# A change to a kernel

A Trainium2 kernel in raw Bass. Each change is traced through the code before it is run; then its result is given, and at the end why.

## The inputs

From the reference program:

~~~python
kernel_name = 'mk_gnn_resnorm_d1_gnn_r8_9c3e14'
_drawn_inputs = setup_inputs
def setup_inputs(seed: int=0):
    np.random.seed(seed)
    _w = jnp.asarray
    def _rec_inputs():
        import jax
        import jax.numpy as jnp
        _gk = jax.random.key(seed)
        x = -0.0008691 + 1 * jax.random.normal(jax.random.fold_in(_gk, 1), (6250, 128), jnp.float32)
        _s = jax.random.randint(jax.random.fold_in(_gk, 2), (100000,), 0, 6250, jnp.int32)
        _d = jax.random.randint(jax.random.fold_in(_gk, 3), (100000,), 0, 6250, jnp.int32)
        _loop = jnp.arange(6250, dtype=jnp.int32)
        src = jnp.concatenate([_s, _d, _loop])
        dst = jnp.concatenate([_d, _s, _loop])
        _o = jnp.argsort(dst, stable=True)
        src = src[_o]
        dst = dst[_o]
        edge_attr_128 = -8.513e-05 + 0.999844 * jax.random.normal(jax.random.fold_in(_gk, 12), (206250, 128), jnp.float32)
        return (x, src, dst, edge_attr_128)
    x, src, dst, edge_attr_128 = _rec_inputs()
    def _L0_gnn_setup():
        import jax, jax.numpy as jnp
        import numpy as np
        N_NODES = 1250
        N_EDGES = 80000
        D = 128
        key = jax.random.key(seed)
        ks = jax.random.split(key, 10)
        sc = 1.0 / np.sqrt(D)
        return {'node_features': jax.random.normal(ks[0], (N_NODES, D), jnp.float32), 'edge_features': jax.random.normal(ks[1], (N_EDGES, D), jnp.float32), 'src': jax.random.randint(ks[2], (N_EDGES,), 0, N_NODES), 'dst': jax.random.randint(ks[3], (N_EDGES,), 0, N_NODES), 'W_node': jax.random.normal(ks[4], (D, D), jnp.float32) * sc, 'b_node': jnp.zeros((D,), jnp.float32), 'W_edge': jax.random.normal(ks[5], (D, D), jnp.float32) * sc, 'b_edge': jnp.zeros((D,), jnp.float32), 'W_msg': jax.random.normal(ks[6], (D, D), jnp.float32) * sc, 'b_msg': jnp.zeros((D,), jnp.float32)}
    _L0_gnn_all = _L0_gnn_setup()
    _L0_gnn_in = {k: v for k, v in _L0_gnn_all.items() if k in ('W_node', 'b_node', 'W_edge', 'b_edge', 'W_msg', 'b_msg')}
    del _L0_gnn_all
    return {'x': x, 'src': src, 'dst': dst, 'edge_attr_128': edge_attr_128, 'L0_gnn_W_node': _L0_gnn_in['W_node'], 'L0_gnn_b_node': _L0_gnn_in['b_node'], 'L0_gnn_W_edge': _L0_gnn_in['W_edge'], 'L0_gnn_b_edge': _L0_gnn_in['b_edge'], 'L0_gnn_W_msg': _L0_gnn_in['W_msg'], 'L0_gnn_b_msg': _L0_gnn_in['b_msg']}
def setup_inputs(seed=0):
    import zlib
    import numpy as np
    out = dict(_drawn_inputs(seed))
    spreads = {'L0_gnn_b_node': (0.0, 0.1), 'L0_gnn_b_edge': (0.0, 0.1), 'L0_gnn_b_msg': (0.0, 0.1)}
    factors = {}
    for name, (base, spread) in spreads.items():
        noise = np.random.default_rng([zlib.crc32(name.encode()), seed]).standard_normal(out[name].shape)
        drawn = base * np.exp(spread * noise) if base else spread * noise
        out[name] = jnp.asarray(drawn.astype(out[name].dtype))
    for name, factor in factors.items():
        out[name] = (out[name] * factor).astype(out[name].dtype)
    return out
~~~

## The kernel

This version passes the check below. Parts that the changes do not touch are left out, as marked.

~~~python
from contextlib import ExitStack
import concourse.bass as bass
from concourse import mybir
ALU = mybir.AluOpType
ACT = mybir.ActivationFunctionType
AX = mybir.AxisListType
F32 = mybir.dt.float32
BF16 = mybir.dt.bfloat16
I32 = mybir.dt.int32
P = 128
D = 128
EPS = 1e-5
SUP = 2048
Q = 4
J = 4
QE = SUP // Q
TILES = Q * J
W = 32
WE = 125
PB = 125
NB = 250
BATCH = 25
SEGS = 5
FILL = 5
FILLS = 5
ROUND_FILLS = SEGS * FILLS
G0 = 7
FIRST = 27
LEAD = 5
EDGE_SLOTS = 3
ONEHOT_SLOTS = 3
COUNT_BANKS = 3
GX = 3
XBLOCKS = 13
X_COLS = 2000
X_LONG = 950
BLOCK = 128
JOBS = 2
NEAR = 3
NEAR_L = 275
FAR = 1.0e5
FB = 1024
def gnn_layer(nc, x, src, dst, edge_attr, w_node, b_node, w_edge, b_edge, w_msg, b_msg, out):
    N = x.shape[0]
    E = edge_attr.shape[0]
    NS = -(-E // SUP)
    FULL = NS - 1
    REPEATED = SUP - (E - FULL * SUP)
    GROUPS = N // NB
    ROUNDS = GROUPS - GX
    B_ROUNDS = GROUPS - G0
    XB = -(-N // P)
    KEYS = 2 * XB
    KPAD = -(-KEYS // 4) * 4
    CHUNKS = N // PB
    N0 = G0 * NB
    SE_COLS = NS * 64 - 80
    NEAR_HIGH = (36, 188)
    JOB_K = (30, 14)
    JOB_N = (N0 + NEAR * NB, 0)
    JOB_L = (1375, 750)
    JOB_DVE = (13, 4)
    JOB_ROWS = (B_ROUNDS - NEAR, G0 - GX)
    JOB_ROUND = (NEAR, B_ROUNDS)
    LOWEST = ((33, -220), (30, -60))
    HIGHEST = ((33, 358), (36, 188))
    SCRATCH, SCRATCH_SAFE = 4800, 51
    TAIL = E - JOB_K[0] * 33 - 175
    PARTS = 3 * XB
# ... lines 70 to 73 left out
    SLOTS = LEAD + ROUNDS * SEGS
    SLOTS_B, SLOTS_A, DEGREES = 9, 17, 13
    group_of = [G0 + m if m < B_ROUNDS else GX + m - B_ROUNDS for m in range(ROUNDS)]
    XSEG = 3
    x_round = [6 + k + (k >= XBLOCKS // 2) for k in range(XBLOCKS)]
    x_slot = [LEAD + SEGS * m + XSEG for m in x_round]
    ordered = [FIRST + i if FIRST + i < NS else FIRST + i - NS + XBLOCKS for i in range(NS - XBLOCKS)]
    PAIRS = -(-(NS - XBLOCKS - LEAD) // 2)
    sup_of, blocks_at, ordered_by, items_by, item_of = [], [], [0], [0], []
    for u in range(SLOTS):
        m, s = divmod(u - LEAD, SEGS)
        pairs = -(-PAIRS * (2 * m + (s >= 2) + (s >= 4)) // (2 * ROUNDS))
        due = u + 1 if u < LEAD else min(NS - XBLOCKS, LEAD + 2 * pairs)
        blocks_at.append(list(range(len(sup_of), len(sup_of) + due - ordered_by[-1])))
        sup_of += ordered[ordered_by[-1]:due]
        item_of += [(t, None) for t in blocks_at[u]]
        ordered_by.append(due)
        if u in x_slot:
            assert not blocks_at[u]
            k = x_slot.index(u)
            blocks_at[u].append(len(sup_of))
            item_of += [(len(sup_of), None), (len(sup_of), k)]
            sup_of.append(k)
        items_by.append(len(item_of))
    ITEMS = len(item_of)
    items_at = [range(items_by[u], items_by[u + 1]) for u in range(SLOTS)]
    first_item = [min(v for v in range(ITEMS) if item_of[v][0] == t) for t in range(NS)]
    last_item = [max(v for v in range(ITEMS) if item_of[v][0] == t) for t in range(NS)]
    slot_of = [next(u for u in range(SLOTS) if t in blocks_at[u]) for t in range(NS)]
    assert x_round[-1] < B_ROUNDS + 2 and sorted(sup_of) == list(range(NS)) and max(len(ts) for ts in blocks_at) <= 2 and ITEMS == NS + XBLOCKS
    X_DONE = [5, 9, 13]
    finishes = [(LEAD + SEGS * (m + 2) + (3 if m == 0 else 0) if m < ROUNDS - 2 else SLOTS, m, None) for m in range(ROUNDS)]
    for i in range(GX):
        u = x_slot[X_DONE[i] - 1] + SEGS
        finishes.append((u if u not in x_slot else u - SEGS + 3, None, i))
    finishes.sort(key=lambda f: f[0])
    finish_slot = [f[0] for f in finishes]
    finish_of = {m: n for n, (u, m, i) in enumerate(finishes) if m is not None}
    finished = [i if m is None else group_of[m] for u, m, i in finishes]
    finish_at = {u: n for n, u in enumerate(finish_slot) if u < SLOTS}
    assert not any(blocks_at[u] for u in finish_at) and len(finish_at) == GROUPS - 2
    ZERO_FIN = 1 + max(n for n, g in enumerate(finished) if g * NB < X_COLS + X_LONG and (g + 1) * NB > X_COLS)
    ZERO_X = finish_slot[ZERO_FIN - 1] + 1
    assert ZERO_X < x_slot[0] and X_COLS >= N0 + P and (GX - 1) * NB + 322 + P <= X_LONG
    LIMIT_B = (37.6, 3.75)
    LIMIT_A = (5.3, 4.0)
    LIMIT_X = (3.0, 2.0)
    for u, m, i in finishes:
        done = FIRST + ordered_by[u]
        if m is None:
            assert LIMIT_X[0] + LIMIT_X[1] * (2 * i + 1) <= X_DONE[i]
        elif m < B_ROUNDS:
            assert LIMIT_B[0] + LIMIT_B[1] * m <= done or done >= NS, m
        else:
            assert done == NS + FIRST - XBLOCKS or LIMIT_A[0] + LIMIT_A[1] * group_of[m] <= done - NS + XBLOCKS, (m, done)
    x_fill = []
    for k in range(XBLOCKS):
        room = (x_round[k] - x_round[k - 1] if k > 0 else 2) * ROUND_FILLS
        x_fill.append([x_round[k] * ROUND_FILLS + XSEG * FILLS - room + 2 + (room - 6) * i // (TILES - 1) for i in range(TILES)])
    pool_loads = sorted([(ROUND_FILLS * (m - 3) + 10, 0, m) for m in range(NEAR, ROUNDS)] + [(x_fill[k][i], 1, k * TILES + i) for k in range(XBLOCKS) for i in range(TILES)])
    with ExitStack() as ctx:
        def sb(name, shape, dt=F32):
            return ctx.enter_context(nc.sbuf_tensor(name, shape, dt))
        def psum(name):
            return ctx.enter_context(nc.psum_tensor(name, [P, 512], F32))
        def sem(name):
            return ctx.enter_context(nc.semaphore(name))
        starts_dram = nc.dram_tensor("starts_dram", [N + 1], F32).ap()
        sums_e = sb("sums_e", [P, SE_COLS])
        group_x = sb("group_x", [P, 2, NB])
        x_hi = sb("x_hi", [P, XB, D], BF16)
        x_rest = sb("x_rest", [P, XB, D])
        SECOND = -(-N // 16) * 16
        region = sb("region", [P, 2 * SECOND])
        counts = [region[:, k * SECOND:k * SECOND + XB * NB // 2].bitcast(BF16).rearrange("p (b n) -> p b n", b=XB) for k in range(2)]
        place_at = [0, SECOND]
        def early(half, n, dt=F32):
            at = place_at[half]
            place_at[half] += n
            assert place_at[half] <= (half + 1) * SECOND
            piece = region[:, at:at + n]
            return piece.bitcast(dt) if dt != F32 else piece
        win_near = [early(1 if r == 2 else 0, NEAR_L, I32) for r in range(NEAR)]
        penalty = early(0, 1024)
        before_words = [early(0, TILES * PB // 2, BF16) for k in range(NEAR)]
        dst_nat = early(1, SUP, I32)
        rel_nat = early(1, SUP // 2, BF16)
        win_b = sums_e[:, SCRATCH:SCRATCH + JOB_L[0]].bitcast(I32)
        before_words += [early(1, TILES * PB // 2, BF16)] * JOBS
        weights = early(1, 3 * D).rearrange("p (n d) -> p n d", n=3)
        unsorted = early(1, SUP // 2, BF16)
        JUNK = 290
        x_gathered = sb("x_gathered", [P, TILES, D])
        spare = x_gathered[:, :, :].rearrange("p t d -> p (t d)")
        win_a = spare[:, 4 * JUNK:4 * JUNK + JOB_L[1]].bitcast(I32)
        x_index = sb("x_index", [P, XBLOCKS, TILES], I32)
        base_x = sb("base_x", [1, XBLOCKS], I32)
        win_of = (win_b, win_a)
        rows_words = sb("rows_words", [64, 1010])
        edges = sb("edges", [P, EDGE_SLOTS, TILES, D])
        onehot = sb("onehot", [P, ONEHOT_SLOTS, TILES, W])
        win_sb = sb("win_sb", [P, 2, D])
        place = sb("place", [P, 2, P])
        row_hot = sb("row_hot", [P, 2, BATCH, P], BF16)
        key_hot = sb("key_hot", [P, 2, BATCH, KPAD], BF16)
        row4 = sb("row4", [P, 2, PB, 4], BF16)
        key4 = sb("key4", [P, 2, PB, 4], BF16)
        rel_col = sb("rel_col", [P, TILES, NS], BF16)
        base_int = sb("base_int", [1, NS], I32)
        pos = sb("pos", [P, NS])
        before_hot = [words.rearrange("p (j n) -> p j n", j=TILES) for words in before_words]
        act_junk = [spare[:, k * JUNK:(k + 1) * JUNK].bitcast(BF16) for k in range(2)]
        dve_junk = [spare[:, (2 + k) * JUNK:(3 + k) * JUNK].bitcast(BF16) for k in range(2)]
        is_last = sb("is_last", [P, 1])
        first_f = sb("first_f", [P, Q])
        last_f = sb("last_f", [P, 1])
        base_nat = sb("base_nat", [P, 1])
        qoff = sb("qoff", [P, Q])
        block_first = sb("block_first", [P, TILES])
        lent = sb("lent", [P, 4 * P])
        words = early(0, NEAR * P)
# ... lines 195 to 214 left out
        edge_total = sb("edge_total", [1, 1])
        group_rows = [rows_words[0:JOB_ROWS[k], k * (NB + 2):k * (NB + 2) + NB + 1] for k in range(JOBS)]
        chunk_rows = rows_words[0:CHUNKS, JOBS * (NB + 2):JOBS * (NB + 2) + PB + 1]
        deg_rows = rows_words[0:CHUNKS, JOBS * (NB + 2) + PB + 1:JOBS * (NB + 2) + 2 * PB + 1]
        limit_x = sb("limit_x", [2 * GX, 1])
        limit = [sb(f"limit{k}", [JOB_ROWS[k], 1]) for k in range(JOBS)]
# ... lines 221 to 266 left out
        fb_deg = region[:, SECOND:SECOND + N]
        fb_edges = edges[:, 0, 0:8, :]
        fb_gathered = edges[:, 1, 0:8, :]
        fb_line = edges[:, 1, 8:10, :].rearrange("p t d -> p (t d)")
        fb_hot = edges[:, 2, :, :].rearrange("p t d -> p (t d)")[:, 0:8 * NB].rearrange("p (j n) -> p j n", j=8)
        fb_dst = sb("fb_dst", [P, 8], I32)
        fb_src = sb("fb_src", [P, 8], I32)
# ... lines 274 to 281 left out
        FIN = 256
# ... lines 283 to 314 left out
        deg_turned = sem("deg_turned")
        deg_copied = sem("deg_copied")
        wm_turned = sem("wm_turned")
        wm_ready = sem("wm_ready")
        weights_mm = sem("weights_mm")
        weights_ready = sem("weights_ready")
        early_done = sem("early_done")
        src_index_ready = sem("src_index_ready")
        x_hi_ready = sem("x_hi_ready")
        x_rest_ready = sem("x_rest_ready")
        x_ready = sem("x_ready")
        dve_chain = sem("dve_chain")
        edge_in = [sem(f"edge_in{k}") for k in range(EDGE_SLOTS)]
        onehot_ready = sem("onehot_ready")
        place_ready = sem("place_ready")
        l1_done = sem("l1_done")
        win_copied = sem("win_copied")
        l2_done = sem("l2_done")
        added = sem("added")
        passed = sem("passed")
        x_index_in = sem("x_index_in")
        rows_in = sem("rows_in")
        win_in = [sem(f"win_in{k}") for k in range(3)]
        key_step = sem("key_step")
        keys_ready = sem("keys_ready")
        keys_turned = sem("keys_turned")
        keys_spread = sem("keys_spread")
        hots_ready = sem("hots_ready")
        bank_filled = sem("bank_filled")
        bank_moved = sem("bank_moved")
        x_mm = sem("x_mm")
        x_taken = sem("x_taken")
        resid_in = [sem(f"resid_in{k}") for k in range(2)]
        fin_mm = sem("fin_mm")
        msg_added = sem("msg_added")
        biased = sem("biased")
        stats_done = sem("stats_done")
        var_ready = sem("var_ready")
        std_ready = sem("std_ready")
        rstd_ready = sem("rstd_ready")
        shift_ready = sem("shift_ready")
        y_ready = sem("y_ready")
        out_done = [sem(f"out_done{k}") for k in range(2)]
        viol_ready = sem("viol_ready")
        viol_summed = sem("viol_summed")
        flag_ready = sem("flag_ready")
# ... lines 361 to 377 left out
        fb_out = sem("fb_out")
        edge_rows = [edge_attr[s * SUP:(s + 1) * SUP, :] if s < FULL else edge_attr[E - SUP:E, :] for s in range(NS)]
        x_groups = x.rearrange("(g h p) d -> g p h d", h=2, p=PB)
        out_groups = out.rearrange("(g h p) d -> g p h d", h=2, p=PB)
        x_bf = x_rest[:, :, :].rearrange("p b d -> p (b d)").bitcast(BF16).rearrange("p (b d h) -> p b d h", d=D, h=2)
        FBFULL = E // FB
        FBN = FBFULL + 1
        FBREP = FB - (E - FBFULL * FB)
        def halves(words):
            both = words.bitcast(BF16).rearrange("p (n h) -> p n h", h=2)
            return both[:, :, 0], both[:, :, 1]
        def window(k, i):
            return max(0, LOWEST[k][0] * i + LOWEST[k][1]), HIGHEST[k][0] * i + HIGHEST[k][1]
        block = ctx.enter_context(nc.Block())
        @block.sync
        def _(sp):
            sp.wait_ge(tail_set, 1)
            sp.dma_start(win_b[PB - 1:PB, 0:E - TAIL], dst[TAIL:E].rearrange("(a b) -> a b", a=1)).then_inc(tail_in, 16)
            def load_edges(t):
                if t >= EDGE_SLOTS:
                    sp.wait_ge(l1_done, first_item[t - EDGE_SLOTS] + 1)
                sp.dma_start(edges[:, t % EDGE_SLOTS, :, :].rearrange("p (q j) d -> p q (j d)", q=Q),
                             edge_rows[sup_of[t]].rearrange("(q p j) d -> p q (j d)", q=Q, j=J)).then_inc(edge_in[t % EDGE_SLOTS], 16)
            def load_small():
                for k, a in enumerate((w_node, w_edge, w_msg)):
                    sp.dma_start(weights[:, k, :], a).then_inc(small_in, 16)
                for k, a in enumerate((b_node, b_edge)):
                    sp.dma_start(bias_col[:, k:k + 1], a.rearrange("(d a) -> d a", a=1)).then_inc(small_in, 16)
                sp.dma_start(bias_m[:, :], b_msg.rearrange("(a d) -> a d", a=1)).then_inc(small_in, 16)
            def load_x(i):
                whole, half = N // P, 21
                if i == 0:
                    sp.dma_start(x_rest[:, 0:half, :], x[0:half * P, :].rearrange("(b p) d -> p b d", p=P)).then_inc(x_in[0], 16)
                else:
                    sp.wait_ge(x_zeroed, 1)
                    sp.dma_start(x_rest[:, half:whole, :], x[half * P:whole * P, :].rearrange("(b p) d -> p b d", p=P)).then_inc(x_in[1], 16)
                    sp.dma_start(x_rest[0:N - whole * P, whole, :], x[whole * P:N, :]).then_inc(x_in[1], 16)
            def load_resid(n):
                if n >= 2:
                    sp.wait_ge(msg_added, 2 * (n - 1))
                sp.dma_start(resid[:, n % 2, :, :], x_groups[finished[n]]).then_inc(resid_in[n % 2], 16)
            def store(n):
                sp.wait_ge(y_ready, 2 * (n + 1))
                sp.dma_start(out_groups[finished[n]], y[:, n % 2, :, :]).then_inc(out_done[n % 2], 16)
            loaded, stored = 0, 0
            sp.wait_ge(dst_in, 48)
            for t in range(NS):
# ... lines 425 to 429 left out
                if t == 3:
                    load_small()
                if LEAD <= t < LEAD + XBLOCKS:
                    k = t - LEAD
                    with nc.allow_non_contiguous_dma(reason="four sources a piece"):
                        sp.dma_start(x_index[:, k, :].rearrange("p (q j) -> p q j", q=Q),
                                     src[k * SUP:(k + 1) * SUP].rearrange("(q p j) -> p q j", q=Q, j=J)).then_inc(x_index_in, 16)
                while loaded < GROUPS and finish_slot[loaded] <= slot_of[t]:
# ... lines 438 to 456 left out
                def fb_load(c, edge_part, dst_part, src_part):
                    sp.wait_ge(fb_chunk_done, c + 1)
                    sp.dma_start(fb_edges, edge_part).then_inc(fb_edge_in, 16)
                    sp.dma_start(fb_dst[:, :], dst_part).then_inc(fb_col_in, 16)
                    sp.dma_start(fb_src[:, :], src_part).then_inc(fb_col_in, 16)
# ... lines 462 to 473 left out
        def _(pool):
# ... lines 475 to 488 left out
            def pass_waits():
                pool.sem_inc(passed, 1)
            def load_job(k):
                pool.wait_ge(job_ready[k], 1)
                pass_waits()
                n = PB - 1 if k == 0 else PB
                pool.indirect_dma_start(out=win_of[k][0:n, :], out_offset=None, in_=dst.rearrange("(r e) -> r e", e=JOB_L[k]),
                                        in_offset=bass.IndirectOffsetOnAxis(ap=job_idx[k][0:n, 0:1], axis=1)).then_inc(job_win_in[k], 16)
            def load_near(r):
                pool.wait_ge(near_ready[r], 1)
                pass_waits()
                pool.indirect_dma_start(out=win_near[r][0:PB, :], out_offset=None, in_=dst.rearrange("(r e) -> r e", e=NEAR_L),
                                        in_offset=bass.IndirectOffsetOnAxis(ap=near_idx[r][0:PB, 0:1], axis=1)).then_inc(near_in[r], 16)
            def load_window(m):
                pool.wait_ge(src_index_ready, m + 1 if m < NEAR else NEAR + sum(1 for r in JOB_ROUND if m >= r))
                if m >= 3:
                    pool.wait_ge(keys_ready, m - 2)
                pass_waits()
                pool.indirect_dma_start(out=win_src[:, m % 3, :], out_offset=None, in_=src.rearrange("(r e) -> r e", e=WE),
                                        in_offset=bass.IndirectOffsetOnAxis(ap=clipped_int[:, m:m + 1], axis=1)).then_inc(win_in[m % 3], 16)
            def split_rest(i):
                words = x_rest[:, i * 7:(i + 1) * 7, :].rearrange("p b d -> p (b d)")
                pool.wait_ge(x_hi_ready, i + 1)
                pool.tensor_tensor(words, words, x_hi[:, i * 7:(i + 1) * 7, :].rearrange("p b d -> p (b d)"), ALU.subtract).then_inc(x_rest_ready, 1)
            def split_low(i):
                words = x_rest[:, i * 7:(i + 1) * 7, :].rearrange("p b d -> p (b d)")
                pool.wait_ge(x_rest_ready, i + 1)
                lower, upper = halves(words)
                pool.tensor_tensor(lower, words, upper, ALU.subtract).then_inc(x_ready, 1)
            load_near(0)
            split_rest(0)
            split_rest(1)
            load_window(0)
            load_near(1)
            for i in range(2, 5):
                split_rest(i)
            load_window(1)
            load_near(2)
            for i in range(5, 7):
                split_rest(i)
            load_job(0)
            for i in range(3):
                split_low(i)
            load_window(2)
            load_job(1)
            for i in range(3, 7):
                split_low(i)
            def load_rows(k, i):
                if i == 0:
                    pool.wait_ge(x_index_in, 16 * XBLOCKS)
                    pool.wait_ge(src_index_ready, NEAR + JOBS)
                    if k > 0:
                        pool.wait_ge(l1_done, last_item[sup_of.index(k - 1)] + 1)
                pool.wait_ge(bank_filled, x_fill[k][i])
                pass_waits()
                pool.indirect_dma_start(out=x_gathered[:, i, :], out_offset=None, in_=x[:, :],
                                        in_offset=bass.IndirectOffsetOnAxis(ap=x_index[:, k, i:i + 1], axis=0)).then_inc(rows_in, 16)
            for fill, kind, at in pool_loads:
                if kind == 0:
                    load_window(at)
                else:
                    load_rows(at // TILES, at % TILES)
            pool.wait_ge(flag_ready, 1)
            flag = pool.value_load(flag_int[0:1, 0:1], min_val=0, max_val=1)
            with pool.If(flag > 0):
                with pool.Fori(0, FBN) as c:
                    pool.wait_ge(fb_chunk_done, c + 1)
                    pool.wait_ge(fb_col_in, (c + 1) * 32)
                    pass_waits()
                    for j in range(8):
                        pool.indirect_dma_start(out=fb_gathered[:, j, :], out_offset=None, in_=x[:, :],
                                                in_offset=bass.IndirectOffsetOnAxis(ap=fb_src[:, j:j + 1], axis=0)).then_inc(fb_x_in, 16)
        @block.tensor
        def _(pe):
            def count_blocks(k):
                pe.wait_ge(before_ready, k + 1)
                for j in range(TILES):
                    mm = pe.matmul(x_ps[0][0:PB, k:k + 1], before_hot[k][0:NS, j, :], ones_bf[0:NS, 0:1], start=(j == 0), stop=(j == TILES - 1))
                mm.then_inc(counted, 1)
            count_blocks(0)
# ... lines 569 to 571 left out
                turned = count_ps[q // 2][:, :].bitcast(BF16).rearrange("p (t c) -> p t c", t=8)
                for j in range(J):
                    mm = pe.transpose(turned[:, (q % 2) * J + j, 0:NS], rel_nat[0:NS, q * QE + j:(q + 1) * QE:J], ident_bf[0:NS, 0:NS])
            mm.then_inc(rel_turned, 1)
            pe.wait_ge(pos_ready, 1)
            pe.transpose(misc_ps[:, 0:NS], pos_nat[0:NS, :, :].rearrange("p q w -> p (q w)"), ident[0:NS, 0:NS])
            pe.transpose(misc_ps[0:1, 128:128 + NS], base_nat[0:NS, 0:1], ident[0:NS, 0:NS])
            pe.transpose(misc_ps[0:1, 256:256 + NS], last_f[0:NS, 0:1], ident[0:NS, 0:NS])
            pe.transpose(misc_ps[0:1, 384:384 + NS], first_f[0:NS, 0:1], ident[0:NS, 0:NS]).then_inc(pos_turned, 1)
            pe.wait_ge(count_taken, 1)
            count_blocks(1)
            def sum_windows(v):
                t, k = item_of[v]
                hot, bank = onehot[:, t % ONEHOT_SLOTS, :, :], win_ps[v % 2]
                pe.wait_ge(onehot_ready, t + 1)
                if v >= 2:
                    pe.wait_ge(win_copied, v - 1)
                    pe.wait_ge(added, v - 1)
                if k is None:
                    pe.wait_ge(edge_in[t % EDGE_SLOTS], 16 * (t // EDGE_SLOTS + 1))
                else:
                    pe.wait_ge(rows_in, 16 * TILES * (k + 1))
                for j in range(J):
                    for q in range(Q):
                        rows = edges[:, t % EDGE_SLOTS, q * J + j, :] if k is None else x_gathered[:, q * J + j, :]
                        mm = pe.matmul(bank[q * W:(q + 1) * W, 0:D], hot[:, q * J + j, :], rows, start=(j == 0), stop=(j == J - 1))
                mm.then_inc(l1_done, 1)
            def place_windows(v):
                t, k = item_of[v]
                pe.wait_ge(win_copied, v + 1)
                pe.wait_ge(place_ready, t + 1)
                pe.matmul(l2_ps[v % 2], win_sb[:, v % 2, :], place[:, t % 2, :], start=True, stop=True).then_inc(l2_done, 1)
            def turn_weights():
                pe.wait_ge(small_in, 96)
                pe.wait_ge(count_taken, NEAR + JOBS)
                pe.transpose(x_ps[0][:, 0:D], weights[:, 2, :], ident[:, :]).then_inc(wm_turned, 1)
            def make_weights():
                pe.wait_ge(wm_ready, 1)
                for k in range(2):
                    pe.matmul(x_ps[0][:, k * D:(k + 1) * D], weights[:, k, :], wm_t, start=True, stop=True)
                pe.matmul(x_ps[0][0:PB, 2 * D:3 * D], bias_rep[:, 0:PB], wm_t, start=True, stop=False)
                pe.matmul(x_ps[0][0:PB, 2 * D:3 * D], ones[0:1, 0:PB], bias_m[:, :], start=False, stop=True).then_inc(weights_mm, 1)
            def turn_slots(k):
                rows = JOB_ROWS[k]
                pe.wait_ge(group_rows_in[k], 32)
                to = misc_ps[:, P:2 * P]
                free_misc()
                misc_slots[0] = NEAR + k + 1
                for i in range(3):
                    mm = pe.transpose(to[0:PB, i * rows:(i + 1) * rows], group_rows[k][:, i:i + NB - 1:2], ident[0:rows, 0:rows])
                mm.then_inc(slots_turned, 1)
            def turn_degrees():
                pe.wait_ge(deg_ready, 1)
                free_misc()
                pe.transpose(misc_ps[0:PB, P:P + CHUNKS], deg_rows[:, :], ident[0:CHUNKS, 0:CHUNKS]).then_inc(deg_turned, 1)
                misc_degrees[0] = 1
            def free_misc():
                if ends[0] > 0:
                    pe.wait_ge(msg_added, 2 * ends[0])
                if turns[0] > 0:
                    pe.wait_ge(keys_spread, turns[0])
                if misc_slots[0] > 0:
                    pe.wait_ge(src_index_ready, misc_slots[0])
                if misc_degrees[0] > 0:
                    pe.wait_ge(deg_copied, 1)
            misc_slots, misc_degrees = [0], [0]
            turns, ends = [0], [0]
            def turn_keys(m):
                pe.wait_ge(keys_ready, m + 1)
                free_misc()
                pe.transpose(turned_keys[0:WE, 0:PB], row_bf[:, :], ident_bf[0:PB, 0:PB])
                pe.transpose(turned_keys[0:WE, P:P + PB], key_bf[:, :], ident_bf[0:PB, 0:PB]).then_inc(keys_turned, 1)
                turns[0] += 1
            def count_fill(g, f):
                if f == 0:
                    pe.wait_ge(hots_ready, g + 1)
                fill = g * FILLS + f
                if fill >= COUNT_BANKS:
                    pe.wait_ge(bank_moved, fill - COUNT_BANKS + 1)
                for k in range(FILL):
                    mm = pe.matmul(count_ps[fill % COUNT_BANKS][:, k * KEYS:(k + 1) * KEYS], row_hot[0:WE, g % 2, f * FILL + k, :],
                                   key_hot[0:WE, g % 2, f * FILL + k, 0:KEYS], start=True, stop=True)
                mm.then_inc(bank_filled, 1)
            def apply_counts(m, piece, pieces):
                if piece == 0:
                    pe.wait_ge(bank_moved, (m + 1) * ROUND_FILLS)
                    if m == 0:
                        pe.wait_ge(x_ready, 7)
# ... lines 660 to 662 left out
                for n in range(PARTS * piece // pieces, PARTS * (piece + 1) // pieces):
                    b, part = n // 3, n % 3
                    rows = x_hi[:, b, :] if part == 0 else x_bf[:, b, :, 1 if part == 1 else 0]
                    mm = pe.matmul(x_ps[m % 2][:, 0:NB], rows, counts[m % 2][:, b, :], start=(n == 0), stop=(n == PARTS - 1))
                if piece == pieces - 1:
                    mm.then_inc(x_mm, 1)
            def finish_group(n):
                u, m, i = finishes[n]
                first = finished[n] * NB
                pe.wait_ge(added, items_by[u])
                if m is not None:
                    pe.wait_ge(x_taken, m + 1)
                    x_sums = group_x[:, m % 2, :]
                else:
                    x_sums = sums_e[:, X_COLS + i * NB:X_COLS + (i + 1) * NB]
                free_misc()
# ... lines 679 to 685 left out
            for u in range(SLOTS):
# ... lines 687 to 698 left out
                m, s = divmod(g, SEGS)
                for f in range(FILLS):
                    count_fill(g, f)
                    if m > 0:
                        apply_counts(m - 1, s * FILLS + f, ROUND_FILLS)
                    for v in items_at[u] if f == 1 else []:
                        place_windows(v)
                    if f == 2 and s == 3 and m + 1 < ROUNDS:
# ... lines 707 to 720 left out
                    if f == 1 and g == DEGREES:
                        turn_degrees()
            pe.wait_ge(viol_ready, 1)
            pe.wait_ge(added, ITEMS)
            pe.matmul(l2_ps[0][0:1, 0:24], ones[:, 0:1], viol[:, :], start=True, stop=True).then_inc(viol_summed, 1)
# ... lines 726 to 731 left out
            with pe.If(flag > 0):
                with pe.Fori(0, FBN) as c:
                    with pe.Fori(0, GROUPS) as g:
# ... lines 735 to 737 left out
                        for bank, rows_of in ((win_ps[0], fb_edges), (win_ps[1], fb_gathered), (x_ps[1], None)):
                            for j in range(8):
                                stationary = rows_of[:, j, :] if rows_of is not None else ones[:, :]
                                mm = pe.matmul(bank[:, 0:NB], stationary, fb_hot[:, j, :], start=(j == 0), stop=(j == 7))
                        mm.then_inc(fb_mm, 1)
# ... lines 743 to 754 left out
        def _(dve):
            steps = [0]
            def link(ins):
                steps[0] += 1
                ins.then_inc(dve_chain, 1)
                dve.wait_ge(dve_chain, steps[0])
            key_steps, ends, nodes = [0], [0], [0]
            def make_onehot(t):
                if t >= ONEHOT_SLOTS:
                    dve.wait_ge(l1_done, last_item[t - ONEHOT_SLOTS] + 1)
                dve.tensor_tensor(onehot[:, t % ONEHOT_SLOTS, :, :], iota_bf[:, 0:W].rearrange("p (a w) -> p a w", a=1).to_broadcast([P, TILES, W]),
                                  rel_col[:, :, sup_of[t]:sup_of[t] + 1].to_broadcast([P, TILES, W]), ALU.is_equal).then_inc(onehot_ready, 1)
            def make_place(t):
                if t >= 2:
                    dve.wait_ge(l2_done, last_item[t - 2] + 1)
                dve.tensor_scalar(place[:, t % 2, :], iota_f[:, :], pos[:, sup_of[t]:sup_of[t] + 1], None, ALU.is_equal).then_inc(place_ready, 1)
            def add_sums(v):
                t, k = item_of[v]
                if k is None:
                    at = dve.value_load(base_int[0:1, sup_of[t]:sup_of[t] + 1], min_val=0, max_val=SE_COLS - P)
                else:
                    at = dve.value_load(base_x[0:1, k:k + 1], min_val=X_COLS, max_val=X_COLS + X_LONG - P)
                dve.wait_ge(l2_done, v + 1)
                if v > 0:
                    dve.wait_ge(added, v)
                if v == 0:
                    dve.wait_ge(zeroed, 1)
                elif t == sup_of.index(SCRATCH_SAFE):
                    dve.wait_ge(zeroed, 2)
                elif k == 0:
                    dve.wait_ge(zeroed, 3)
                to = sums_e[:, bass.ds(at, P)]
                dve.tensor_tensor(to, to, l2_ps[v % 2], ALU.add).then_inc(added, 1)
            def make_hots(g):
# ... lines 789 to 791 left out
                if g >= 2:
                    dve.wait_ge(bank_filled, (g - 1) * FILLS)
                for hot, four, width in ((row_hot, row4, P), (key_hot, key4, KPAD)):
                    shape = [WE, BATCH, width // 4, 4]
# ... lines 796 to 800 left out
            def key_link(ins, count=1):
                key_steps[0] += 1
                ins.then_inc(key_step, 1)
# ... lines 804 to 823 left out
            def add_message(n):
                g, k = finished[n], n % 2
                dve.wait_ge(fin_mm, n + 1)
                dve.wait_ge(resid_in[k], 16 * (n // 2 + 1))
                if n >= 2:
                    dve.wait_ge(out_done[k], 16 * (n // 2))
                for h in range(2):
                    dve.scalar_tensor_tensor(y[:, k, h, :], misc_ps[0:PB, FIN + h * D:FIN + (h + 1) * D], recip[:, 2 * g + h:2 * g + h + 1],
                                             resid[:, k, h, :], ALU.mult, ALU.add).then_inc(msg_added, 1)
            def add_bias(n):
                g, k = finished[n], n % 2
                dve.wait_ge(msg_added, 2 * (n + 1))
                for h in range(2):
                    dve.scalar_tensor_tensor(y[:, k, h, :], bias_row[:, :], has_edge[:, 2 * g + h:2 * g + h + 1], y[:, k, h, :],
                                             ALU.mult, ALU.add).then_inc(biased, 1)
            def take_stats(n):
                k = n % 2
                dve.wait_ge(biased, 2 * (n + 1))
                for h in range(2):
                    dve.bn_stats(stats[:, k, h, :], y[:, k, h, :]).then_inc(stats_done, 1)
            def take_variance(n):
                k = n % 2
                dve.wait_ge(stats_done, 2 * (n + 1))
                if n >= 2:
                    dve.wait_ge(y_ready, 2 * (n - 1))
                for h in range(2):
                    dve.bn_aggr(mean_var[:, k, h, :], stats[:, k, h, :]).then_inc(var_ready, 1)
            def make_scale(n):
                k = n % 2
                dve.wait_ge(std_ready, n + 1)
                dve.reciprocal(rstd[:, k, :], stddev[:, k, :]).then_inc(rstd_ready, 1)
                dve.wait_ge(rstd_ready, n + 1)
                dve.scalar_tensor_tensor(shift[:, k, :], mean_var[:, k, :, 0], -1.0, rstd[:, k, :], ALU.mult, ALU.mult).then_inc(shift_ready, 1)
            def block_counts(k):
                shape = [NS, TILES, PB]
                dve.tensor_tensor(before_hot[k][0:NS, :, :], block_first[0:NS, :].rearrange("p (j a) -> p j a", a=1).to_broadcast(shape),
                                  before_node[k][0:NS, :].rearrange("p (a n) -> p a n", a=1).to_broadcast(shape), ALU.is_lt).then_inc(before_ready, 1)
            def begin_near(r):
                dve.wait_ge(counted, r + 1)
                link(dve.tensor_scalar(near_base[r][:, 0:1], x_ps[0][0:PB, r:r + 1], float(BLOCK), -float(BLOCK), ALU.mult, ALU.add))
                dve.sem_inc(count_taken, 1)
                link(dve.tensor_scalar(near_base[r][:, 1:2], near_base[r][:, 0:1], 0.0, float(E - NEAR_L), ALU.max, ALU.min))
                dve.tensor_copy(near_idx[r][:, :], near_base[r][:, 1:2]).then_inc(near_ready[r], 1)
            def begin_job(k):
                dve.wait_ge(counted, NEAR + k + 1)
                link(dve.tensor_scalar(job_base[k][:, 0:1], x_ps[0][0:PB, NEAR + k:NEAR + k + 1], float(BLOCK), -float(BLOCK), ALU.mult, ALU.add))
                dve.sem_inc(count_taken, 1)
                link(dve.tensor_scalar(job_base[k][:, 1:2], job_base[k][:, 0:1], 0.0, float(E - JOB_L[k]), ALU.max, ALU.min))
                dve.tensor_copy(job_idx[k][:, :], job_base[k][:, 1:2]).then_inc(job_ready[k], 1)
                if k == 0:
                    link(dve.tensor_scalar(job_base[k][:, 1:2], job_base[k][:, 1:2], tail_cols[0:PB, 0:1], tail_cols[0:PB, 1:2], ALU.mult, ALU.add))
            def count_nodes(k, i0, i1):
                if i0 == 0:
                    dve.wait_ge(job_win_in[k], 16)
                    if k == 0:
                        dve.wait_ge(tail_in, 16)
                for i in range(i0, i1):
                    lo, hi = window(k, i)
                    nodes[0] += 1
                    if nodes[0] > 2:
                        dve.wait_ge(node_counted, nodes[0] - 2)
                    dve.tensor_scalar(dve_junk[nodes[0] % 2][0:PB, 0:hi - lo], win_of[k][0:PB, lo:hi], job_node[k][:, i:i + 1], None, ALU.is_lt, ALU.add,
                                      accum_out=job_cnt[k][:, i:i + 1]).then_inc(node_counted, 1)
            def end_job(k):
                n, kd = JOB_K[k], JOB_DVE[k]
                dve.wait_ge(node_counted, nodes[0])
                dve.wait_ge(signs_done[k], n - kd)
                link(dve.tensor_tensor(job_rel[k][:, 0:kd], job_cnt[k][:, 0:kd], job_off[k][:, 0:kd], ALU.add))
                link(dve.scalar_tensor_tensor(job_rel[k][:, kd:n], job_cnt[k][:, kd:n], 0.5, job_off[k][:, kd:n], ALU.mult, ALU.add))
                link(dve.tensor_scalar(job_start[k][:, :], job_rel[k][:, :], job_base[k][:, 1:2], None, ALU.add))
                dve.sem_inc(starts_ready[k], 1)
            def find_near(r):
                dve.wait_ge(near_in[r], 16)
                for i in range(3):
                    hi = NEAR_HIGH[0] * i + NEAR_HIGH[1]
                    nodes[0] += 1
                    if nodes[0] > 2:
                        dve.wait_ge(node_counted, nodes[0] - 2)
                    dve.tensor_scalar(dve_junk[nodes[0] % 2][0:PB, 0:hi], win_near[r][0:PB, 0:hi], near_node[r][:, i:i + 1], None, ALU.is_lt, ALU.add,
                                      accum_out=near_cnt[r][:, i:i + 1]).then_inc(node_counted, 1)
                dve.wait_ge(node_counted, nodes[0])
                link(dve.tensor_scalar(near_start[r][:, :], near_cnt[r][:, :], near_base[r][:, 1:2], None, ALU.add))
                take_slots(r, 1, near_start[r][:, :].rearrange("p (i g) -> p i g", g=1))
            def check_near(r):
                limit_r = (LIMIT_B[0] + LIMIT_B[1] * r) * SUP
                dve.scalar_tensor_tensor(check_junk[0:PB, 0:3], near_cnt[r][:, :], 0.0, near_high[:, :], ALU.add, ALU.is_ge,
                                         accum_out=viol[0:PB, 8 + r:9 + r])
                link(dve.tensor_scalar(check_junk[0:PB, 64:65], near_start[r][:, 2:3], float(limit_r), None, ALU.is_gt, ALU.add,
                                       accum_out=viol[0:PB, 20 + r:21 + r]))
            def check_job(k):
                n = JOB_K[k]
                dve.scalar_tensor_tensor(check_junk[0:PB, 0:n], job_rel[k][:, :], 0.0, job_high[k][:, :], ALU.add, ALU.is_ge,
                                         accum_out=viol[0:PB, 4 + 2 * k:5 + 2 * k])
                if k == 0:
                    dve.scalar_tensor_tensor(check_junk[0:PB, 127:128], job_cnt[k][:, 0:1], 0.0, tail_cols[0:PB, 1:2], ALU.is_le, ALU.mult,
                                             accum_out=viol[0:PB, 15:16])
                link(dve.scalar_tensor_tensor(check_junk[0:PB, 64:64 + n], job_rel[k][:, :], 0.0, job_low[k][:, :], ALU.add, ALU.is_le,
                                              accum_out=viol[0:PB, 5 + 2 * k:6 + 2 * k]))
            def take_slots(r, rows, found):
                at = slice(r, r + rows)
                link(dve.tensor_copy(first_slot[:, :, at], found))
                dve.tensor_scalar(clipped_int[:, at], first_slot[:, 0, at], float(E - WE), None, ALU.min)
                link(dve.tensor_scalar(clipped[:, at], first_slot[:, 0, at], float(E - WE), None, ALU.min))
                dve.sem_inc(src_index_ready, 1)
                dve.tensor_tensor(slot_mid[:, at], first_slot[:, 1, at], clipped[:, at], ALU.subtract)
                dve.tensor_tensor(slot_end[:, at], first_slot[:, 2, at], clipped[:, at], ALU.subtract)
                link(dve.tensor_tensor(slot_low[:, at], first_slot[:, 0, at], clipped[:, at], ALU.subtract))
            def make_slots(k):
                dve.wait_ge(slots_turned, k + 1)
                take_slots(JOB_ROUND[k], JOB_ROWS[k], misc_ps[0:PB, P:P + 3 * JOB_ROWS[k]].rearrange("p (i g) -> p i g", i=3))
            def check_slots():
                dve.tensor_scalar(check_junk[0:PB, 0:ROUNDS], slot_end[:, :], float(WE), None, ALU.is_gt, ALU.add, accum_out=viol[0:PB, 18:19])
                dve.tensor_scalar(check_junk[0:PB, 32:32 + B_ROUNDS - 1], slot_low[:, 0:B_ROUNDS - 1], 0.0, None, ALU.is_gt, ALU.add,
                                  accum_out=viol[0:PB, 11:12])
                link(dve.tensor_scalar(check_junk[0:PB, 64:64 + ROUNDS - B_ROUNDS], slot_low[:, B_ROUNDS:ROUNDS], 0.0, None, ALU.is_gt, ALU.add,
                                       accum_out=viol[0:PB, 12:13]))
            def check_order(i):
                part = rel_col[:, 4 * i:4 * (i + 1), :]
                junk = lent[:, :].bitcast(BF16)[:, 0:4 * NS].rearrange("p (t c) -> p t c", t=4)
                link(dve.tensor_scalar(junk, part, 0.0, None, ALU.is_ge))
                link(dve.scalar_tensor_tensor(junk, part, float(W), junk, ALU.is_lt, ALU.mult, accum_out=inside[:, i:i + 1]))
                if i == 3:
                    link(dve.tensor_reduce(viol[:, 0:1], inside[:, :], AX.X, ALU.add))
            def check_sorted():
                link(dve.scalar_tensor_tensor(unsorted[0:NS, 0:SUP - 1], dst_nat[0:NS, 1:SUP], 0.0, dst_nat[0:NS, 0:SUP - 1], ALU.add, ALU.is_lt, accum_out=viol[0:NS, 2:3]))
# ... lines 949 to 960 left out
            def make_degrees():
                dve.wait_ge(chunk_rows_in, 32)
                dve.tensor_scalar(check_junk[0:2 * GX, 16:17], chunk_rows[0:2 * GX, PB:PB + 1], limit_x[:, 0:1], None, ALU.is_gt, ALU.add,
                                  accum_out=viol[0:2 * GX, 13:14])
                link(dve.tensor_tensor(deg_rows[:, :], chunk_rows[:, 1:PB + 1], chunk_rows[:, 0:PB], ALU.subtract))
                dve.sem_inc(deg_ready, 1)
            def copy_degrees():
                dve.wait_ge(deg_turned, 1)
                link(dve.tensor_copy(degree[:, :], misc_ps[0:PB, P:P + CHUNKS]))
                dve.sem_inc(deg_copied, 1)
                dve.tensor_scalar(has_edge[:, :], degree[:, :], 1.0, None, ALU.min)
                link(dve.tensor_scalar(recip[:, :], degree[:, :], 1.0, None, ALU.max))
                link(dve.reciprocal(recip[:, :], recip[:, :]))
            def copy_weights():
                dve.wait_ge(weights_mm, 1)
                dve.tensor_copy(w_both[:, :, :], x_ps[0][:, 0:2 * D].rearrange("p (k d) -> p k d", k=2))
                link(dve.tensor_copy(bias_row[:, :], x_ps[0][0:PB, 2 * D:3 * D]))
                dve.sem_inc(weights_ready, 1)
# ... lines 979 to 1174 left out
                def fb_iota(h):
                    return fb_line[:, h * PB:(h + 1) * PB].rearrange("p (a n) -> p a n", a=1)
# ... lines 1177 to 1184 left out
                def fb_link(ins):
                    fb_steps[0] += 1
                    ins.then_inc(fb_step, 1)
                    dve.wait_ge(fb_step, fb_steps[0])
# ... lines 1189 to 1211 left out
        def _(act):
# ... lines 1213 to 1216 left out
            def copy_windows(v):
                act.wait_ge(l1_done, v + 1)
                if v >= 2:
                    act.wait_ge(l2_done, v - 1)
                act.copy(win_sb[:, v % 2, :], win_ps[v % 2][:, 0:D]).then_inc(win_copied, 1)
# ... lines 1222 to 1235 left out
            def send_starts(k):
                act.wait_ge(starts_ready[k], 1)
                act.dma_start(starts_dram[JOB_N[k]:JOB_N[k] + PB * JOB_K[k]].rearrange("(p k) -> p k", k=JOB_K[k]), job_start[k][:, :]).then_inc(starts_out, 16)
                if k == 0:
                    act.dma_start(starts_dram[N:N + 1].rearrange("(a b) -> a b", a=1), edge_total[:, :]).then_inc(starts_out, 16)
            def fetch_starts(k):
                act.wait_ge(starts_out, (32, 48)[k])
                n0 = group_of[JOB_ROUND[k]] * NB
                n1 = n0 + JOB_ROWS[k] * NB
                act.dma_start(group_rows[k][:, 0:NB], starts_dram[n0:n1].rearrange("(g n) -> g n", n=NB)).then_inc(group_rows_in[k], 16)
                with nc.allow_non_contiguous_dma(reason="one column"):
                    act.dma_start(group_rows[k][:, NB:NB + 1], starts_dram[n0 + 1:n1 + 1].rearrange("(g n) -> g n", n=NB)[:, NB - 1:NB]).then_inc(group_rows_in[k], 16)
            def send_near():
                act.wait_ge(src_index_ready, NEAR)
                for r in range(NEAR):
                    act.dma_start(starts_dram[N0 + r * NB:N0 + (r + 1) * NB].rearrange("(p k) -> p k", k=2), near_start[r][:, 0:2]).then_inc(near_sent, 16)
            def fetch_chunks():
                act.wait_ge(near_sent, NEAR * 16)
                act.dma_start(chunk_rows[:, 0:PB], starts_dram[0:N].rearrange("(g n) -> g n", n=PB)).then_inc(chunk_rows_in, 16)
                with nc.allow_non_contiguous_dma(reason="one column"):
                    act.dma_start(chunk_rows[:, PB:PB + 1], starts_dram[1:N + 1].rearrange("(g n) -> g n", n=PB)[:, PB - 1:PB]).then_inc(chunk_rows_in, 16)
            def copy_hi(i):
                act.wait_ge(x_in[0], 16)
                if i >= 3:
                    act.wait_ge(x_in[1], 32)
                words = x_rest[:, i * 7:(i + 1) * 7, :].rearrange("p b d -> p (b d)")
                act.copy(x_hi[:, i * 7:(i + 1) * 7, :].rearrange("p b d -> p (b d)"), halves(words)[1]).then_inc(x_hi_ready, 1)
            def spread_keys(m):
                act.wait_ge(keys_turned, m + 1)
                if m >= 2:
                    act.wait_ge(hots_ready, SEGS * (m - 1))
                for four, at in ((row4, 0), (key4, P)):
                    ins = act.copy(four[0:WE, m % 2, :, :], turned_keys[0:WE, at:at + PB].rearrange("p (w a) -> p w a", a=1).to_broadcast([WE, PB, 4]))
                ins.then_inc(keys_spread, 1)
            def move_bank(fill):
                m, f = divmod(fill, ROUND_FILLS)
                act.wait_ge(bank_filled, fill + 1)
                if f == 0 and m == 1:
                    act.wait_ge(early_done, 1)
                if f == 0 and m >= 2:
                    act.wait_ge(x_mm, m - 1)
                act.copy(counts[m % 2][:, :, f * FILL * 2:(f + 1) * FILL * 2],
                         count_ps[fill % COUNT_BANKS][:, 0:FILL * KEYS].rearrange("p (n b) -> p b n", b=XB)).then_inc(bank_moved, 1)
            def take_x(m):
                act.wait_ge(x_mm, m + 1)
                if m >= 2:
                    act.wait_ge(fin_mm, finish_of[m - 2] + 1)
                act.copy(group_x[:, m % 2, :], x_ps[m % 2][:, 0:NB]).then_inc(x_taken, 1)
            def take_root(n):
                k = n % 2
                act.wait_ge(var_ready, 2 * (n + 1))
                act.activation(stddev[:, k, :], mean_var[:, k, :, 1], ACT.Sqrt, bias=eps_col[0:PB, 0:1]).then_inc(std_ready, 1)
            def normalize(n):
                k = n % 2
                act.wait_ge(shift_ready, n + 1)
                for h in range(2):
                    act.activation(y[:, k, h, :], y[:, k, h, :], ACT.Identity, bias=shift[:, k, h:h + 1], scale=rstd[:, k, h:h + 1]).then_inc(y_ready, 1)
# ... lines 1293 to 1359 left out
def edge_rows_at(parts, c):
    return parts[bass.ds(c, 1)].rearrange("a p j d -> (a p) j d")
def dst_rows_at(parts, c):
    return parts[bass.ds(c, 1)].rearrange("a p j -> (a p) j")
_INS = ["x", "src", "dst", "edge_attr_128", "L0_gnn_W_node", "L0_gnn_b_node", "L0_gnn_W_edge", "L0_gnn_b_edge",
        "L0_gnn_W_msg", "L0_gnn_b_msg"]
def kernel(**inputs):
# ... lines 1367 to 1372 left out
    for name in _INS:
        a = _np.ascontiguousarray(inputs[name])
        arrays[f"in_{name}_dram"] = a
        args.append(nc.dram_tensor(f"in_{name}_dram", a.shape, _mybir.dt.from_np(a.dtype), kind="ExternalInput").ap())
    out = nc.dram_tensor("out_dram", inputs["x"].shape, _mybir.dt.float32, kind="ExternalOutput").ap()
# ... lines 1378 to 1381 left out
~~~

## The check

Each version is built for the chip and then run in the instruction-level simulator with its race detector on. The run must end, and the outputs must be finite and agree with the reference within bounds. A version can fail by a data race, a semaphore race, a deadlock, NaN or inf, wrong values, a read of memory that it has not written, or a refusal by the build. The simulator fills memory that was never written with NaN and refuses most reads of bytes that still belong to an earlier tile.

## Change 1, to the kernel above

~~~diff
--- before.py
+++ after.py
@@ -34,6 +34,9 @@
 XBLOCKS = 13
 X_COLS = 2000
 X_LONG = 950
+X_TILES = 24
+X_LEAD = 10
+X_PACE = 1.5
 BLOCK = 128
 JOBS = 2
 NEAR = 3
@@ -126,10 +129,7 @@
             assert LIMIT_B[0] + LIMIT_B[1] * m <= done or done >= NS, m
         else:
             assert done == NS + FIRST - XBLOCKS or LIMIT_A[0] + LIMIT_A[1] * group_of[m] <= done - NS + XBLOCKS, (m, done)
-    x_fill = []
-    for k in range(XBLOCKS):
-        room = (x_round[k] - x_round[k - 1] if k > 0 else 2) * ROUND_FILLS
-        x_fill.append([x_round[k] * ROUND_FILLS + XSEG * FILLS - room + 2 + (room - 6) * i // (TILES - 1) for i in range(TILES)])
+    x_fill = [[int(x_round[k] * ROUND_FILLS + XSEG * FILLS - X_LEAD - X_PACE * (TILES - 1 - i)) for i in range(TILES)] for k in range(XBLOCKS)]
     pool_loads = sorted([(ROUND_FILLS * (m - 3) + 10, 0, m) for m in range(NEAR, ROUNDS)] + [(x_fill[k][i], 1, k * TILES + i) for k in range(XBLOCKS) for i in range(TILES)])
     with ExitStack() as ctx:
         def sb(name, shape, dt=F32):
@@ -163,13 +163,13 @@
         weights = early(1, 3 * D).rearrange("p (n d) -> p n d", n=3)
         unsorted = early(1, SUP // 2, BF16)
         JUNK = 290
-        x_gathered = sb("x_gathered", [P, TILES, D])
+        x_gathered = sb("x_gathered", [P, X_TILES, D])
         spare = x_gathered[:, :, :].rearrange("p t d -> p (t d)")
         win_a = spare[:, 4 * JUNK:4 * JUNK + JOB_L[1]].bitcast(I32)
         x_index = sb("x_index", [P, XBLOCKS, TILES], I32)
         base_x = sb("base_x", [1, XBLOCKS], I32)
         win_of = (win_b, win_a)
-        rows_words = sb("rows_words", [64, 1010])
+        rows_words = spare[0:64, TILES * D:TILES * D + 1010]
         edges = sb("edges", [P, EDGE_SLOTS, TILES, D])
         onehot = sb("onehot", [P, ONEHOT_SLOTS, TILES, W])
         win_sb = sb("win_sb", [P, 2, D])
@@ -333,7 +333,7 @@
         added = sem("added")
         passed = sem("passed")
         x_index_in = sem("x_index_in")
-        rows_in = sem("rows_in")
+        rows_in = [sem(f"rows_in{k}") for k in range(2)]
         win_in = [sem(f"win_in{k}") for k in range(3)]
         key_step = sem("key_step")
         keys_ready = sem("keys_ready")
@@ -537,12 +537,15 @@
                 if i == 0:
                     pool.wait_ge(x_index_in, 16 * XBLOCKS)
                     pool.wait_ge(src_index_ready, NEAR + JOBS)
-                    if k > 0:
-                        pool.wait_ge(l1_done, last_item[sup_of.index(k - 1)] + 1)
+                n = k * TILES + i
+                if n == TILES:
+                    pool.wait_ge(viol_ready, 1)
+                if n >= X_TILES:
+                    pool.wait_ge(l1_done, last_item[sup_of.index((n - X_TILES) // TILES)] + 1)
                 pool.wait_ge(bank_filled, x_fill[k][i])
                 pass_waits()
-                pool.indirect_dma_start(out=x_gathered[:, i, :], out_offset=None, in_=x[:, :],
-                                        in_offset=bass.IndirectOffsetOnAxis(ap=x_index[:, k, i:i + 1], axis=0)).then_inc(rows_in, 16)
+                pool.indirect_dma_start(out=x_gathered[:, n % X_TILES, :], out_offset=None, in_=x[:, :],
+                                        in_offset=bass.IndirectOffsetOnAxis(ap=x_index[:, k, i:i + 1], axis=0)).then_inc(rows_in[k % 2], 16)
             for fill, kind, at in pool_loads:
                 if kind == 0:
                     load_window(at)
@@ -590,10 +593,10 @@
                 if k is None:
                     pe.wait_ge(edge_in[t % EDGE_SLOTS], 16 * (t // EDGE_SLOTS + 1))
                 else:
-                    pe.wait_ge(rows_in, 16 * TILES * (k + 1))
+                    pe.wait_ge(rows_in[k % 2], 16 * TILES * (k // 2 + 1))
                 for j in range(J):
                     for q in range(Q):
-                        rows = edges[:, t % EDGE_SLOTS, q * J + j, :] if k is None else x_gathered[:, q * J + j, :]
+                        rows = edges[:, t % EDGE_SLOTS, q * J + j, :] if k is None else x_gathered[:, (k * TILES + q * J + j) % X_TILES, :]
                         mm = pe.matmul(bank[q * W:(q + 1) * W, 0:D], hot[:, q * J + j, :], rows, start=(j == 0), stop=(j == J - 1))
                 mm.then_inc(l1_done, 1)
             def place_windows(v):
~~~

### Trace

1. Hunks in order.
 - Constants: `X_TILES = 24`, `X_LEAD = 10`, `X_PACE = 1.5`.
 - `x_fill`: a new closed form for the `bank_filled` thresholds. It also changes the sorted order of `pool_loads`.
 - Buffers: `x_gathered` goes from 16 to 24 tiles. `rows_words` stops being a tensor and becomes columns 2048 to 3058 of `spare`.
 - Semaphores: `rows_in` becomes a list of two.
 - `load_rows`: gains a `viol_ready` wait and a new reuse wait on `l1_done`, with the slot now `n % X_TILES`.
 - `sum_windows`: waits on the parity semaphore and reads slot `(k * TILES + q * J + j) % X_TILES`.

2. Constants by hand. N = 6250 and E = 206250, so NS = 101. GROUPS = 25, ROUNDS = 22, B_ROUNDS = 18, JOB_ROWS = (15, 4), CHUNKS = 50. `x_round` is 6 to 11, then 13 to 19.

3. Thresholds. For k=0, the base is 6·25 + 15 − 10 = 155. Entry i=0 gives int(132.5) = 132 and i=15 gives 155. For k=1 the range is 157 to 180; for k=12 (round 19) it is 457 to 480. Each block ends before the next starts (155 < 157), so n rises monotonically in `pool_loads`. The largest threshold, 480, is below the 550 fills that exist.

4. Could PE reach the sums of x block k before the Pool queue may issue its last gather, and so block forever? The old last threshold was 25r + 15 − 25 + 2 + 19 = 25r + 11 for room 25, which is 161 at r=6 (room 50 gives 117 + 44 = 161 too). The new last is 25r + 5, which is 155, six fills earlier. The call to `sum_windows` lies in left-out lines. The item belongs to slot 38, and `place_windows` runs there at f=1. If g is u − LEAD, slot 38 begins with 165 fills done. Any position the old 161 satisfied, 155 satisfies as well.

5. Window loads interleaved on the Pool queue have keys 25(m−3)+10: m=8 at 135, m=9 at 160, m=10 at 185. `load_window(8)` comes among block 0's gathers, and `load_window(9)` among block 1's. Each needs only `keys_ready` m−2 from an older round. Nothing later in the queue is needed for those.

6. Reuse of slots. Gather n writes slot n mod 24, whose previous holder is gather n−24, which belongs to block (n−24)//16.
 - n = 16 to 23 go to slots 16 to 23, with no earlier gather in them.
 - n = 24 (k=1, i=8) goes to slot 0, last used by n=0 of block 0. The wait names block 0.
 - n = 39 goes to slot 15, last n=15, block 0; (15)//16 = 0 agrees.
 - n = 40 goes to slot 16, last n=16, block 1; 16//16 = 1 agrees.
 - n = 207 (k=12, i=15) goes to slot 15, last n=183, block 11; 183//16 = 11 agrees.
 The awaited value is `last_item[sup_of.index(...)] + 1`, the x item of that block. `l1_done` is raised by `mm.then_inc(l1_done, 1)` on the last matmul. The Trainium skill's TensorE page says matmuls start and complete in program order, so all reads of that block are over.

7. Does that wait make a cycle? At n=24 (threshold 169) Pool waits for block 0's sums. Those need gathers 0 to 15, already queued at thresholds up to 155; windows up to m=9 (160) are queued before. At n=40 (threshold int(194.5) = 194) Pool waits for block 1, whose last gather n=31 came at 180. No cycle follows from these waits.

8. Parity semaphores: can `rows_in[k % 2]` reach 256·(k//2+1) with increments from block k+2? The first gather of block k+2 is n = 16k+32, and its wait names block (16k+8)//16 = k. It is issued only after block k's matmuls, hence after PE passed its wait. For k=0, the count is exactly 256 from 16 gathers; for k=2, 512; for k=12, 1792. Block k+1 counts on the other semaphore. Only full totals are waited for, which the skill's DMA page demands. A single semaphore would have mixed blocks k and k+1; the split removes that.

9. Index agreement. The load takes `x_index[:, k, i]` with i = q·4+j into slot (16k+i) mod 24; PE reads `(k * TILES + q * J + j) % X_TILES`. For k=1, q=2, j=0, both give 24 mod 24 = 0. Each operand is one `[128, 128]` tile of SBUF, legal as moving data.

10. The new alias. `act_junk` and `dve_junk` take columns 0 to 1160, `win_a` 1160 to 1910. `rows_words` starts at 16·128 = 2048 and ends at 3058, within 24·128 = 3072. The printed row views end at column 755 of it. No early tenants overlap. Block 0's gathers write columns 0 to 2047 only, so they cannot touch live rows. By tensor sizes alone, SBUF growth is 4096 − 4040 = 56 bytes a partition; the whole total cannot be formed.

11. First overwrite of `rows_words` is n=16. Who still uses it?
 - DMA writes of `group_rows` are awaited by `pe.wait_ge(group_rows_in[k], 32)`, those of `chunk_rows` by `dve.wait_ge(chunk_rows_in, 32)`.
 - PE reads in `turn_slots` are covered by `src_index_ready` at NEAR + JOBS = 5, waited at i=0.
 - PE reads `deg_rows` in `turn_degrees` at g = 13, f = 1, around fill 66. Pool waits `bank_filled` 157 before n=16, and that increment is from a later PE matmul, so the transpose has finished.
 - DVE reads in `make_degrees` write `viol` column 13, and the `limit` comparisons in `check_limits` (left out) also feed `viol`. `pool.wait_ge(viol_ready, 1)` at `n == TILES` is meant to stand after them. PE reduces all of `viol` after that same semaphore, so it must follow every `viol` writer.

12. Is `viol_ready` raised early enough? The increment is in left-out DVE lines. If DVE raised it only after work of slot 43, PE would stall on block 1 while Pool waits. The printed checks use early data: `check_sorted` reads `dst_nat` and `unsorted` in `region`, which counts of round 1 overwrite after `early_done`; `turn_degrees` is at g = 13. All inputs exist long before fill 157 (round 6), so an early increment is plausible but not visible. It stays open rather than shown as a fault.

13. Early tenants of slots 0 to 15. Old first gather threshold was 117, now 132, and `src_index_ready` 5 is still waited, after `end_job` has awaited `node_counted` and `signs_done`. Later start only adds margin. The fallback's gathers use `edges`, not `x_gathered`.

14. Weighing. Slot reuse, parity counts, indices and the overlay agree on first, middle and last trips. The riskiest new access is the gather n=16 over `rows_words`, closed by `pool.wait_ge(viol_ready, 1)` together with the `bank_filled` wait. The remaining risk is a deadlock if `viol_ready` is raised late in the unseen DVE lines; then, less likely, an unseen user of `rows_words`. The forecast is that the version will pass.

Verdict before the run: it passes the check (chance of passing: 77 in 100).

### Result

The version passed the check.

## Why change 1 passed

A near version failed with a semaphore race:

~~~text
SemaphoreRace: PE (I-4864) waits for semaphore $165 rows_in >= 256, which can be met by Pool (I-666) (incremented it to 16), Pool (I-671) (incremented it to 32), Pool (I-682) (incremented it to 48), Pool (I-687) (incremented it to 64), Pool (I-692) (incremented it to 80), Pool (I-697) (incremented it to 96), Pool (I-702) (incremented it to 112), Pool (I-707) (incremented it to 128), Pool (I-712) (incremented it to 144), Pool (I-717) (incremented it to 160), Pool (I-722) (incremented it to 176), Pool (I-727) (incremented it to 192), Pool (I-732) (incremented it to 208), Pool (I-737) (incremented it to 224), Pool (I-742) (incremented it to 240), Pool (I-747) (incremented it to 256) and also by [cut]
~~~

From that version to this one:

~~~diff
--- before.py
+++ after.py
@@ -334,5 +334,5 @@
         passed = sem("passed")
         x_index_in = sem("x_index_in")
-        rows_in = sem("rows_in")
+        rows_in = [sem(f"rows_in{k}") for k in range(2)]
         win_in = [sem(f"win_in{k}") for k in range(3)]
         key_step = sem("key_step")
@@ -546,5 +546,5 @@
                 pass_waits()
                 pool.indirect_dma_start(out=x_gathered[:, n % X_TILES, :], out_offset=None, in_=x[:, :],
-                                        in_offset=bass.IndirectOffsetOnAxis(ap=x_index[:, k, i:i + 1], axis=0)).then_inc(rows_in, 16)
+                                        in_offset=bass.IndirectOffsetOnAxis(ap=x_index[:, k, i:i + 1], axis=0)).then_inc(rows_in[k % 2], 16)
             for fill, kind, at in pool_loads:
                 if kind == 0:
@@ -594,5 +594,5 @@
                     pe.wait_ge(edge_in[t % EDGE_SLOTS], 16 * (t // EDGE_SLOTS + 1))
                 else:
-                    pe.wait_ge(rows_in, 16 * TILES * (k + 1))
+                    pe.wait_ge(rows_in[k % 2], 16 * TILES * (k // 2 + 1))
                 for j in range(J):
                     for q in range(Q):
~~~

The place most easily broken is the overlap the change creates. Gathers n=16 to 23 (block 1) go to tiles 16 to 23, which no earlier gather has used, so no `l1_done` wait on block 0 stands before them. Apart from waits that block 0's first gather has already met, and `load_window(9)`, which is queued among them, they wait only for `viol_ready` and their fills, from 157 up, and n=16 to 21, with fills up to 165, can be in flight with block 0's gathers.

In the near version both blocks raise one `rows_in`. The message lists sixteen Pool increments, 16 to 256, that meet PE's `rows_in >= 256`, "and also by" others, which are cut off; likely these are block 1's gathers. Then 256 need not mean that all of block 0 has landed. The skill's DMA page gives the rule: where DMAs in flight share one semaphore, early completions of a later one can fill the count that a wait for an earlier one expects.

`rows_in[k % 2]`, with the wait `16 * TILES * (k // 2 + 1)`, separates neighbours. Blocks k and k+2 still share a semaphore, but gather 16k+32, the first of block k+2, waits on `l1_done` for block (16k+8)//16 = k, so PE has passed block k's wait. The original kernel could use one semaphore because its wait `if k > 0` at `i == 0` held block k until block k-1's sums were done.

The moved `rows_words` is guarded by `viol_ready` before n=16; its increment is not printed.

On a chip. No chip run of this version is shown, and a pass in the simulator leaves that open.

The trace in hindsight. The forecast was right. Step 8 decided it: the 16k+32 recount and the remark that a single semaphore "would have mixed blocks k and k+1", which fits the near version's message. Step 5 is false in "Each needs only `keys_ready` m−2": `load_window` also waits `src_index_ready`, 4 for m=8, 9 and 10; block 0's first gather, queued earlier at 132, already waits for 5, so nothing changes. Step 12 is false in that `check_sorted` reads `unsorted`: the printed call reads `dst_nat` and writes `unsorted` as its output; both lie in the second half of `region`, so the point about `early_done` stands. Step 4 rested on g being u − LEAD, step 11 on left-out `check_limits` and the place of `viol_ready`, step 12 on that increment being early. The run settles, for the simulator, that Pool is not stuck on `viol_ready` and that no race on `rows_words` is reported.

To carry over. When a gather buffer grows so that the next block's DMAs can start before the current block is consumed, check that the two blocks no longer count on one semaphore, unless the next block's increments are ordered after the current block's, and that reuse of each semaphore is ordered after the earlier wait on it or after the increments which that wait counted.
